# A change to a kernel

A Trainium2 kernel in raw Bass. Each change is traced through the code before it is run; then its result is given, and at the end why.

## The inputs

From the reference program:

~~~python
kernel_name = 'mk_sandwich_d1_jaxref_r4_c7c149'
~~~

The reference program's inputs, by name, type and shape:

~~~text
L0_attn_x: float32 [2, 4096, 256]
L0_attn_rms_w: float32 [256]
L0_attn_W_in: float32 [256, 1024]
L0_attn_conv_w: float32 [512, 1, 4]
L0_attn_conv_b: float32 [512]
L0_attn_W_x: float32 [512, 544]
L0_attn_W_dt: float32 [512, 512]
L0_attn_A_log: float32 [512, 16]
L0_attn_W_out: float32 [512, 256]
L0_ffn_router_w1: float32 [256, 128]
L0_ffn_router_w2: float32 [128, 16]
L0_ffn_w1: float32 [16, 256, 512]
L0_ffn_w2: float32 [16, 256, 512]
L0_ffn_w3: float32 [16, 512, 256]
~~~

## The kernel

This version passes the check below. Parts that the changes do not touch are left out, as marked.

~~~python
from contextlib import ExitStack
import concourse.bass as bass
from concourse import mybir
ALU = mybir.AluOpType
ACT = mybir.ActivationFunctionType
AX = mybir.AxisListType
F32 = mybir.dt.float32
U32 = mybir.dt.uint32
P = 128
T = 512
SUB = T // P
DM = 256
DI = 512
NS = 16
TAPS = 4
KC = DM // P
DC = DI // P
UNITS = 64
QUADS = UNITS // 4
EPS = 1e-5
# ... lines 21 to 23 left out
CAP = 64
FC = DFF // P
CW = DM + 4
AHEAD = 2
HALO = TAPS - 1
XW = T + HALO
# ... lines 30 to 55 stand in the diff
    if t == UNITS - 1:
        return t - 2
# ... lines 58 to 60 left out
def atleast(eng, sem, value):
    if isinstance(value, int) and value <= 0:
        return
    eng.wait_ge(sem, value)
def sandwich(nc, x, rms_w, W_in, conv_w, conv_b, W_x, W_dt, A_log, W_out, r_w1, r_w2, w1, w2, w3, out):
    B, S, _ = x.shape
    assert B == 2 and S % T == 0
    TILES = B * (S // T)
    xf = x.rearrange("b s d -> (b s) d")
    outf = out.rearrange("b s d -> (b s) d")
    hid_dram = nc.dram_tensor("hidden_scratch", [B * S, DM], F32, kind="Internal").ap()
    acc_dram = nc.dram_tensor("combine_scratch", [B * S, CW], F32, kind="Internal").ap()
    lg_dram = nc.dram_tensor("logits_scratch", [B * E, S], F32, kind="Internal").ap()
    bc_dram = nc.dram_tensor("bc_scratch", [2, 2, 4, 4, T], F32, kind="Internal").ap()
    tab_dram = nc.dram_tensor("token_table", [B * E * (P // (B * E)) * CAP, 1], U32, kind="Internal").ap()
    with ExitStack() as whole:
        def sem(name):
            return whole.enter_context(nc.semaphore(name))
        ident = whole.enter_context(nc.sbuf_tensor("ident", [P, P], F32))
# ... lines 80 to 83 left out
def scan_layers(nc, sem, TILES, S, ident, mhalf, xf, outf, rms_w, W_in, conv_w, conv_b, W_x, W_dt, A_log, W_out,
                r_w1, r_w2, hid_dram, acc_dram, lg_dram, bc_dram):
    with ExitStack() as ctx:
        def sb(name, shape, dt=F32):
            return ctx.enter_context(nc.sbuf_tensor(name, shape, dt))
        def ps(name, shape):
            return ctx.enter_context(nc.psum_tensor(name, shape, F32))
        pa = ps("pa", [P, 3, T])
        pb = ps("pb", [P, 2, T])
        py = ps("py", [P, T])
        pp = ps("pp", [P, T])
        po = ps("po", [P, T])
# ... lines 96 to 98 left out
        w_bc = sb("w_bc", [P, DC, 2 * NS])
        w_out = sb("w_out", [P, DC, DM])
        rw1 = sb("rw1", [P, KC, ROUTER])
        rw2 = sb("rw2", [P, E])
        cb = sb("cb", [P, DC])
        rms = sb("rms", [P, KC])
# ... lines 105 to 114 stand in the diff
        rs = sb("rs", [P, 2 * SUB])
        mean = sb("mean", [P, SUB])
        nm = sb("nm", [P, SUB])
        pad = sb("pad", [P, 1], U32)
        r1 = sb("r1", [P, 2, SUB])
# ... lines 120 to 126 stand in the diff
        c_rep = sb("c_rep", [P, 2, 4, T])
        bq = sb("bq", [P, 2, 4, T])
# ... lines 129 to 131 left out
        st2 = sb("st2", [P, SUB, 6])
        pad2 = sb("pad2", [P, 1], U32)
        mv2 = sb("mv2", [P, SUB, 2])
        var2 = sb("var2", [P, SUB])
# ... lines 136 to 146 stand in the diff
            sem("w_x_loaded"), sem("w_in_loaded"), sem("conv_loaded"), sem("w_dt_loaded"), sem("a_log_loaded"),
            sem("w_out_loaded"), sem("zeros_stored"))
        s_id, s_const, s_sel, s_zero, s_win, s_nega = (
# ... lines 150 to 154 left out
        s_bd, s_bp = sem("even_inputs_ready"), sem("odd_inputs_ready")
        s_hc, s_sum, s_gate = sem("hc_ready"), sem("y_summed"), sem("y_gated")
        d_x, s_st, s_pw, s_nm, s_xn = (sem("x_loaded"), sem("stats_step"), sem("rstd_ready"), sem("mean_scaled"),
                                       sem("x_normalised"))
# ... lines 159 to 168 stand in the diff
        s_z2, s_x1, d_x1, s_hid, d_hid = (sem("z_normalised"), sem("x1_ready"), sem("x1_stored"), sem("hid_ready"),
                                          sem("hid_stored"))
        s_ht, s_hte, s_rh, s_raw, s_rs, s_w2, s_lg, d_lg = (
            sem("ht_bank"), sem("ht_copied"), sem("router_hidden"), sem("router_copied"), sem("router_silu"),
            sem("logits_bank"), sem("logits_ready"), sem("logits_stored"))
        def rows(i, par):
            if isinstance(i, int):
                return par * S + (i // 2) * T
            return (i - par) * (T // 2) + par * S
# ... lines 178 to 187 left out
        with nc.Block() as block:
            @block.sync
            def _(sp):
                def settled(*values):
                    for value in values:
                        if not isinstance(value, int):
                            sp.compute_val(value)
# ... lines 195 to 210 stand in the diff
                        atleast(sp, s_hc, QUADS * (i - 1))
                        for r in range(4):
# ... lines 213 to 234 stand in the diff
                def post(t, j, par):
                    if t == POST["store_x1"]:
                        sp.wait_ge(s_x1, j + 1)
# ... lines 238 to 244 stand in the diff
                            sp.compute_val(col * 4)
                        sp.wait_ge(s_lg, j + 1)
                        sp.dma_start(lg_dram[par * E:(par + 1) * E, bass.ds(col, T)], ht[0:E, 1, :]).then_inc(d_lg, 16)
                def step(i, par, has_late, has_prev, has_cur, has_next, has_second):
                    for t in range(UNITS):
# ... lines 250 to 257 left out
                        if has_prev:
                            post(t, i - 1, 1 - par)
# ... lines 260 to 266 stand in the diff
                sp.dma_start(cwb, conv_w.rearrange("c o k -> (o c k)").unsqueeze(0).broadcast_to((P, DI * TAPS))).then_inc(d_conv, 16)
                sp.dma_start(cb[:], conv_b.rearrange("(c p) -> p c", p=P), allow_slow_non_contiguous=True).then_inc(d_conv, 16)
# ... lines 269 to 290 left out
            def _(pe):
                def sum_states(quad, i):
                    c, g = quad // 4, quad % 4
                    pe.wait_ge(s_hc, QUADS * i + quad + 1)
                    if g == 0:
                        atleast(pe, s_gate, DC * i + c)
                    for j in range(4):
                        mm = pe.matmul(py[32 * j:32 * j + 32, :], blk[:], h[:, quad % 4, j, :],
                                       start=(g == 0), stop=(g == 3), tile_position=(0, 32 * j))
# ... lines 300 to 306 stand in the diff
                            bank_free("turn", k)
                            for s in range(SUB):
                                mm = pe.transpose(pp[:, s * P:(s + 1) * P], xt[:, s, k * P:(k + 1) * P], ident[:])
                            mm.then_inc(s_pp, 1)
                    for m in range(DC):
                        for n, at in enumerate(PREP["pe_xs"][m]):
                            if t == at:
# ... lines 314 to 319 left out
                                if n == 3:
                                    mm.then_inc(s_pp, 1)
                        if t == PREP["pe_res"][m]:
                            bank_free("res", m)
                            for k in range(KC):
# ... lines 325 to 336 stand in the diff
                                if n == 0:
                                    bank_free("dt", c)
                                for k in (2 * n, 2 * n + 1):
                                    mm = pe.matmul(pp[:], w_dtx[:, k, c * P:(c + 1) * P], xs[:, k, :],
# ... lines 341 to 353 stand in the diff
                            if step == 0:
                                pe.wait_ge(s_gate, DC * j + DC)
                                atleast(pe, s_raw, j)
# ... lines 357 to 362 left out
                            if step % 4 == 3:
                                mm.then_inc(s_wo, 1)
                    for k, at in enumerate(POST["pe_ht"]):
                        if t == at:
                            pe.wait_ge(s_hid, j + 1)
# ... lines 368 to 373 stand in the diff
                                mm = pe.transpose(po[:, s * P:(s + 1) * P], hid[:, s, k * P:(k + 1) * P], ident[:])
                            mm.then_inc(s_ht, 1)
                    for k in range(KC):
                        if t == POST["pe_w1"][k]:
# ... lines 378 to 382 left out
                def logits(j, last):
                    pe.wait_ge(s_rs, j + 1)
                    if last:
                        pe.wait_ge(s_raw, j + 1)
                    else:
                        pe.wait_ge(s_z, 2 * (j + 1) + 2)
# ... lines 389 to 410 stand in the diff
                    if t == PREP["pe_xs"][0][0]:
                        pe.wait_ge(s_win, 2)
                    if t == PREP["pe_xs"][DC - 1][-1] + 1:
# ... lines 414 to 430 left out
                        for j in range(4):
                            for r in range(4):
                                mm = pe.matmul(py[32 * r:32 * r + 32, 16 * j:16 * j + 16], ident[:, 32 * j:32 * j + 32],
                                               a_nat[:].rearrange("p c (g r) -> p r c g", r=4)[:, r],
                                               start=True, stop=True, tile_position=(0, 32 * r))
# ... lines 436 to 442 stand in the diff
                pe.wait_ge(d_wout, 48)
                all_steps(pe, step)
# ... lines 445 to 450 stand in the diff
                            ins = act.activation(xt[:, s, :], xt[:, s, :], ACT.Identity, scale=rs[:, SUB + s:SUB + s + 1],
                                                 bias=nm[:, s:s + 1])
                        ins.then_inc(s_xn, 1)
                def prep(t, i, par):
                    def filled(name, k=0):
                        act.wait_ge(s_pp, NU * i + use(name, k) + 1)
                        return pp[:]
                    for k in range(KC):
                        if t == PREP["act_turn"][k]:
# ... lines 460 to 470 stand in the diff
                            full = filled("xs", m)
                            atleast(act, s_u, DC * i)
                            act.activation(xs[:, m, :], full, ACT.Identity, bias=cb[:, m:m + 1]).then_inc(s_free, 1)
                        if t == PREP["act_res"][m]:
                            full = filled("res", m)
# ... lines 476 to 492 stand in the diff
                    for c in range(DC):
                        if t == PREP["abs"][c]:
                            full = filled("dt", c)
                            atleast(act, d_rep[c], REP_DMAS * i)
                            act.activation(du[:, c, 1, :], full, ACT.Abs).then_inc(s_abs, 1)
                        if t == PREP["exp"][c]:
                            act.wait_ge(s_abs, DC * i + c + 1)
# ... lines 500 to 513 stand in the diff
                            ins = act.activation(z[:, s, :], z[:, s, :], ACT.Identity, scale=rs2[:, s:s + 1],
                                                 bias=nm2[:, s:s + 1])
                        ins.then_inc(s_z2, 1)
                    if t == POST["hid"]:
# ... lines 518 to 523 stand in the diff
                        ins.then_inc(s_hid, 1)
                    for k, at in enumerate(POST["act_ht"]):
                        if t == at:
                            act.wait_ge(s_ht, 2 * j + k + 1)
                            if k == 0:
                                atleast(act, d_lg, 16 * j)
                                atleast(act, s_w2, j)
                            act.copy(ht[:, k, :], po[:]).then_inc(s_hte, 1)
                    if t == POST["raw"]:
                        act.wait_ge(s_rh, j + 1)
                        act.copy(ht[:, 0, :], po[:]).then_inc(s_raw, 1)
                    if t == POST["silu"]:
                        act.wait_ge(s_raw, j + 1)
                        act.activation(ht[:, 0, :], ht[:, 0, :], ACT.Silu).then_inc(s_rs, 1)
                    if t == POST["act_lg"]:
                        act.wait_ge(s_w2, j + 1)
                        act.copy(ht[0:E, 1, :], po[0:E, :]).then_inc(s_lg, 1)
# ... lines 541 to 547 left out
                def step(i, par, has_late, has_prev, has_cur, has_next, has_second):
                    for t in range(UNITS):
# ... lines 550 to 553 left out
                        if has_cur:
                            prep(UNITS + t, i, par)
                        if has_next:
                            prep(t, i + 1, 1 - par)
# ... lines 558 to 573 stand in the diff
                            act.wait_ge(s_wxt, 1 + j)
                            act.copy(wxt[:, j, :], pa[:, j % 2, :]).then_inc(s_wxc, 1)
# ... lines 576 to 588 left out
            def _(v):
                def head(t, i):
                    if t == 0:
# ... lines 592 to 594 left out
                        ins.then_inc(s_st, 1)
                    if t == 1:
                        v.wait_ge(s_st, 3 * i + 1)
                        v.memset(pad[:], 0)
# ... lines 599 to 610 stand in the diff
                        if t == PREP["o1"][c]:
                            v.wait_ge(s_sp, n + 1)
                            v.scalar_tensor_tensor(out=du[:, c, 0, :], in0=pp[:], scalar=0.0, in1=du[:, c, 1, :],
                                                   op0=ALU.max, op1=ALU.add).then_inc(s_free, 1)
# ... lines 615 to 625 stand in the diff
                            ins = v.bn_stats(st2[:, s, :], src[:, s, :])
                        ins.then_inc(s_dp, 1)
                    if at == 1:
                        v.wait_ge(s_dp, 6 * j + base + 1)
                        v.memset(pad2[:], 0)
# ... lines 631 to 641 stand in the diff
                            v.wait_ge(s_wo, 2 * j + half + 1)
                            if half == 0:
                                v.wait_ge(d_xo, 16 * (j + 1))
                                v.wait_ge(s_r1, j + 1)
                                atleast(v, d_x1, 16 * j)
                                atleast(v, s_hid, j)
                            for s in (2 * half, 2 * half + 1):
                                ins = v.scalar_tensor_tensor(out=z[:, s, :], in0=xo[:, s, :], scalar=r1[:, par, s:s + 1],
# ... lines 650 to 656 stand in the diff
                            stats(z, 0, j, k)
                        if t == POST["stats"][1] + k:
                            if k == 0:
                                v.wait_ge(s_x1, j + 1)
                            stats(z, 3, j, k)
                def inputs(quad, i):
# ... lines 663 to 681 stand in the diff
                    v.tensor_tensor_scan(h[:, quad % 4, t % 4, :], pa[:, decay_bank(t), :], bq[:, quad % 2, t % 4, :],
                                         carry[:, par, t:t + 1], ALU.mult, ALU.add).then_inc(s_scan, 1)
                def save(quad, i, par):
                    v.wait_ge(s_scan, UNITS * i + 4 * quad + 4)
# ... lines 686 to 691 left out
                def step(i, par, has_late, has_prev, has_cur, has_next, has_second):
                    for t in range(UNITS):
                        if has_cur:
                            scan(t, i, par)
                        if t == 0 and has_prev:
# ... lines 697 to 706 stand in the diff
                        if has_next:
# ... lines 708 to 713 left out
                        if t % 16 == GATED_AT and t > 16 and has_cur:
                            gated(t // 16 - 1, i, par)
# ... lines 716 to 721 stand in the diff
                v.memset(zeros[:], 0.0).then_inc(s_zero, 1)
                v.memset(carry[:], 0.0).then_inc(s_const, 1)
# ... lines 724 to 730 left out
                for k in range(KC):
                    for tap in range(TAPS):
                        ins = v.tensor_tensor(w_c[:, k, tap, :], w_c[:, k, HALO, :], taps[:, tap], ALU.mult)
                ins.then_inc(s_win, 1)
                for k in range(KC):
                    ins = v.tensor_scalar(w_res[:, k, :], w_res[:, k, :], rms[:, k:k + 1], None, ALU.mult)
# ... lines 737 to 745 stand in the diff
                    prep(t - UNITS, 1, 1)
                    head(t - HEAD_AT, 1)
                v.wait_ge(s_const, 3)
# ... lines 749 to 751 left out
            def _(pool):
                def head(t, i):
                    if t == 3:
# ... lines 755 to 757 left out
                        pool.tensor_tensor(rs[:], var[:], mhalf[:], ALU.pow).then_inc(s_pw, 1)
                        pool.wait_ge(s_pw, i + 1)
                        pool.tensor_tensor(nm[:], mean[:], rs[:, SUB:], ALU.mult).then_inc(s_nm, 1)
# ... lines 761 to 767 stand in the diff
                    for n, at in enumerate(POST["pow"]):
                        if t == at:
                            pool.wait_ge(s_dp, 6 * j + 3 * n + 3)
                            if n == 0:
                                atleast(pool, s_hid, j)
                            else:
                                pool.wait_ge(s_z2, j + 1)
                            pool.tensor_tensor(rs2[:], var2[:], mhalf[:, 0:SUB], ALU.pow).then_inc(s_pw2, 1)
                            pool.wait_ge(s_pw2, 2 * j + n + 1)
# ... lines 777 to 783 stand in the diff
                        pool.wait_ge(d_rep[c], REP_DMAS * (i + 1))
                    if quad == 1:
                        pool.wait_ge(d_brep, BC_DMAS * (i + 1))
                    atleast(pool, s_scan, UNITS * i + 4 * quad - 4)
                    pool.tensor_tensor(bq[:, 1], rep[:, c % 2, :, 1, :],
                                       b_rep[:, g // 2, :].unsqueeze(1).broadcast_to((P, 4, T)), ALU.mult).then_inc(s_bp, 1)
                def states(quad, i, par):
                    if quad == 0:
                        pool.wait_ge(d_crep, BC_DMAS * (i + 1))
                    pool.wait_ge(s_carry, QUADS * i + quad + 1)
                    pool.tensor_tensor(h[:, quad % 4], h[:, quad % 4],
# ... lines 795 to 801 stand in the diff
                        elif t % 4 == 0 and t > 0 and has_cur:
                            states(t // 4 - 1, i, par)
                        if has_late:
# ... lines 805 to 826 left out
def experts(nc, sem, B, S, ident, mhalf, outf, w1, w2, w3, hid_dram, acc_dram, lg_dram, tab_dram):
# ... lines 828 to 831 left out
    RING = 8
    GROUP = 4
    TAKEN = -3.0e38
    with ExitStack() as ctx:
        def sb(name, shape, dt=F32):
            return ctx.enter_context(nc.sbuf_tensor(name, shape, dt))
        def ps(name, shape):
            return ctx.enter_context(nc.psum_tensor(name, shape, F32))
# ... lines 840 to 848 left out
        second = sb("second", [P, 1])
# ... lines 850 to 886 left out
        d_lg, s_k, s_ka, s_kt = sem("lg_loaded"), sem("selection_step"), sem("selection_exp"), sem("selection_spread")
# ... lines 888 to 1185 left out
~~~

## The check

Each version is built for the chip and then run in the instruction-level simulator with its race detector on. The run must end, and the outputs must be finite and agree with the reference within bounds. A version can fail by a data race, a semaphore race, a deadlock, NaN or inf, wrong values, a read of memory that it has not written, or a refusal by the build. The simulator fills memory that was never written with NaN and refuses most reads of bytes that still belong to an earlier tile.

## Change 1, to the kernel above

~~~diff
--- before.py
+++ after.py
@@ -30,26 +30,31 @@
 REP_DMAS = 16 * 16
 BC_DMAS = 4 * 16
 PREP = dict(
-    pe_turn=(-12, -11), act_turn=(-12, -11), halo=-10,
-    pe_xs=((-10, -9, -8, -7), (-6, -5, -4, -3), (0, 1, 2, 3), (4, 5, 6, 7)), act_xs=(-6, -2, 4, 8), silu=9,
-    pe_bc=11, act_bc=12, store_bc=13, load_c=14, load_b=60, sel=(55, 56),
-    pe_dt=((13, 14), (18, 19), (23, 24), (36, 37)), abs=(15, 20, 25, 38), exp=(16, 21, 26, 39), o1=(17, 22, 27, 40),
-    pe_res=(27, 29, 31, 33), act_res=(29, 31, 33, 35), keep_r=24,
-    ln=41, s=(42, 44, 46, 48), o2=(43, 45, 47, 49), o3=(44, 46, 48, 50), u=(45, 47, 49, 51), rep=(51, 63, 79, 95))
+    pe_turn=(-21, -19), act_turn=(-20, -18), halo=-17,
+    pe_xs=((-17, -16, -15, -14), (-12, -11, -10, -9), (-7, -6, -5, -4), (-2, -1, 0, 1)), act_xs=(-12, -7, -2, 3), silu_x=4,
+    pe_bc=(6, 7), act_bc=9, store_bc=10, load_c=11, load_b=60, sel=(58, 55, 111, 115),
+    pe_dt=((10, 11), (16, 17), (22, 23), (36, 37)), abs=(13, 18, 25, 39), exp=(14, 19, 26, 40), o1=(15, 21, 27, 41),
+    pe_res=(28, 30, 32, 34), act_res=(30, 32, 34, 36), silu_g=84, keep_r=24,
+    ln=44, s=(47, 49, 51, 53), o2=(48, 50, 52, 54), o3=(49, 51, 53, 55), u=(50, 52, 54, 56), rep=(52, 63, 79, 95))
 FIRST_SLOT = PREP["pe_turn"][0]
 POST = dict(
     load=-13, pe_out=(9, 10, 11, 12, 15, 16, 19, 20), dve_z=(13, 21), stats=(23, 34), pow=(26, 37), z2=29, x1=31,
-    store_x1=34, hid=40, store_hid=42, pe_ht=(44, 46), act_ht=(45, 47), pe_w1=(49, 50), raw=51, silu=73, pe_w2=85,
-    act_lg=86, store_lg=87)
+    store_x1=34, hid=57, store_hid=59, pe_ht=(60, 62), act_ht=(61, 63), pe_w1=(65, 66), raw=68, silu=84, pe_w2=86,
+    act_lg=88, store_lg=89)
 HEAD_AT = 30
 SUM_AFTER = 10
 GATED_AT = 8
+VECTOR_QUADS = (0, 2, 4, 6, 8, 10, 12, 13, 14, 15)
+POOL_QUADS = (1, 3, 5, 7, 9, 11)
+NV, NP = len(VECTOR_QUADS), len(POOL_QUADS)
+SPREADS = ((0, 0, 0), (2, 1, 2), (1, 0, 13), (3, 0, 15))
 USES = ([("turn", k) for k in range(KC)] + [("xs", m) for m in range(DC)] + [("bc", 0)] + [("dt", c) for c in range(3)]
         + [("res", m) for m in range(DC)] + [("dt", 3)])
 NU = len(USES)
-NFREE = NU + DC
 def use(name, k=0):
     return USES.index((name, k))
+def made_by(quads, quad):
+    return sum(q < quad for q in quads)
 def decay_bank(t):
     return 1 if t == UNITS - 1 else t % 3
 def bank_before(t):
@@ -105,10 +110,12 @@
         a_nat = sb("a_nat", [P, DC, NS])
         neg_a = sb("neg_a", [P, UNITS])
         blk = sb("blk", [P, 32])
-        sel_b = sb("sel_b", [2 * NS, 2, P])
+        sel_b = sb("sel_b", [4 * NS, 4, P])
         zeros = sb("zeros", [P, CW])
         xt = sb("xt", [P, SUB, DM])
-        mid = sb("mid", [P, KC * XW + SUB * DM])
+        xnt = sb("xnt", [P, KC, XW])
+        xo = sb("xo", [P, SUB, DM])
+        eps = sb("eps", [P, 2])
         st = sb("st", [P, SUB, 6])
         mv = sb("mv", [P, SUB, 2])
         var = sb("var", [P, 2 * SUB])
@@ -120,7 +127,7 @@
         halo = sb("halo", [P, 2, KC, HALO])
         xs = sb("xs", [P, DC, T])
         gate = sb("gate", [P, 2, DC, T])
-        bc = sb("bc", [2 * NS, T])
+        bc = sb("bc", [4 * NS, T])
         du = sb("du", [P, DC, 2, T])
         rep = sb("rep", [P, 2, 4, 2, T])
         b_rep = sb("b_rep", [P, 2, T])
@@ -136,11 +143,10 @@
         mean2 = sb("mean2", [P, SUB])
         rs2 = sb("rs2", [P, SUB])
         nm2 = sb("nm2", [P, SUB])
-        hid = sb("hid", [P, SUB, DM])
-        ht = sb("ht", [P, KC, T])
-        xnt = mid[:, 0:KC * XW].rearrange("p (k t) -> p k t", k=KC)
-        xo = mid[:, KC * XW:].rearrange("p (s d) -> p s d", s=SUB)
-        logs = mid[:, 0:DC * T].rearrange("p (c t) -> p c t", c=DC)
+        late = sb("late", [P, DC * T])
+        hid = late[:, 0:SUB * DM].rearrange("p (s d) -> p s d", s=SUB)
+        ht = late[:, SUB * DM:].rearrange("p (k t) -> p k t", k=KC)
+        logs = late[:].rearrange("p (c t) -> p c t", c=DC)
         wxs, wxt, wdt = h[:, 0], h[:, 1], h[:, 2]
         cwb = h[:, 3].rearrange("p q t -> p (q t)")
         d_wx, d_win, d_conv, d_wdt, d_alog, d_wout, d_zero = (
@@ -159,10 +165,11 @@
         s_r1, s_halo = sem("r1_kept"), sem("halo_kept")
         s_pp, s_free = sem("prep_bank_full"), sem("prep_bank_free")
         s_xs, s_sg = sem("xs_ready"), sem("gate_ready")
-        d_bcs, d_crep, d_brep, s_brep = sem("bc_stored"), sem("c_loaded"), sem("b_loaded"), sem("b_spread")
+        d_bcs, d_crep, d_brep, s_brep = (sem("bc_stored"), sem("c_loaded"), sem("b_loaded"),
+                                         [sem(f"b_spread_{n}") for n in range(len(SPREADS))])
         s_abs, s_sp, s_o1, s_ln, s_s, s_o2 = (sem("softplus_abs"), sem("softplus_exp"), sem("softplus_head"),
                                               sem("softplus_ln"), sem("softplus_sum"), sem("softplus_rest"))
-        s_u = sem("u_ready")
+        s_dt, s_u = sem("dt_ready"), sem("u_ready")
         d_rep = [sem(f"rep_loaded_{c}") for c in range(DC)]
         d_xo, s_wo, s_z, s_dp, s_pw2, s_nm2 = (sem("xo_loaded"), sem("out_product"), sem("z_ready"), sem("post_step"),
                                                sem("post_rstd"), sem("post_mean_scaled"))
@@ -195,16 +202,13 @@
                 def load_x(i, par):
                     atleast(sp, s_pp, NU * (i - 1) + KC)
                     sp.dma_start(xt[:], xf[bass.ds(rows(i, par), T), :].rearrange("(s p) d -> p s d", p=P)).then_inc(d_x, 16)
-                def load_xo(i, par, next_tile):
-                    settled(DC * (i + 2), i)
-                    if next_tile:
-                        sp.wait_ge(s_o2, DC * (i + 2))
+                def load_xo(i, par):
                     atleast(sp, s_x1, i)
-                    sp.dma_start(xo, xf[bass.ds(rows(i, par), T), :].rearrange("(s p) d -> p s d", p=P)).then_inc(d_xo, 16)
+                    sp.dma_start(xo[:], xf[bass.ds(rows(i, par), T), :].rearrange("(s p) d -> p s d", p=P)).then_inc(d_xo, 16)
                 def prep(t, i, par):
                     if t == PREP["store_bc"]:
-                        sp.wait_ge(s_free, NFREE * i + use("bc") + 1)
-                        sp.dma_start(bc_dram[par].rearrange("w g r t -> (w g r) t"), bc[:]).then_inc(d_bcs, 16)
+                        sp.wait_ge(s_free, NU * i + use("bc") + 1)
+                        sp.dma_start(bc_dram[par].rearrange("w g r t -> (w g r) t"), bc[32 * par:32 * par + 32, :]).then_inc(d_bcs, 16)
                     if t == PREP["load_c"]:
                         settled(16 * (i + 1), QUADS * (i - 1))
                         sp.wait_ge(d_bcs, 16 * (i + 1))
@@ -213,22 +217,22 @@
                             sp.dma_start(c_rep[32 * r:32 * r + 32, par],
                                          bc_dram[par, 1, :, r, :].unsqueeze(0).broadcast_to((32, 4, T))).then_inc(d_crep, 16)
                     if t == PREP["load_b"]:
-                        atleast(sp, s_bp, 8 * i)
+                        atleast(sp, s_bp, NP * i)
                         for r in range(4):
                             sp.dma_start(b_rep[32 * r:32 * r + 32],
                                          bc_dram[par, 0, 1::2, r, :].unsqueeze(0).broadcast_to((32, 2, T))).then_inc(d_brep, 16)
                     for c in range(DC):
                         if t == PREP["rep"][c]:
                             ready = DC * i + c + 1
-                            used, made = ((UNITS * (i - 1) + 16 * (c + 2) + 16, 8 * (i - 1) + 2 * (c + 2) + 2) if c < 2 else
-                                          (UNITS * i + 16 * (c - 2) + 16, 8 * i + 2 * (c - 2) + 2))
-                            filled = NFREE * i + NU + c + 1
-                            settled(ready, filled, used, made)
-                            sp.wait_ge(s_free, filled)
+                            tile, quad = (i - 1, 4 * (c + 2) + 4) if c < 2 else (i, 4 * (c - 2) + 4)
+                            used, even, odd = (UNITS * tile + 4 * quad, NV * tile + made_by(VECTOR_QUADS, quad),
+                                               NP * tile + made_by(POOL_QUADS, quad))
+                            settled(ready, used, even, odd)
+                            sp.wait_ge(s_dt, ready)
                             sp.wait_ge(s_u, ready)
                             atleast(sp, s_exp, used)
-                            atleast(sp, s_bd, made)
-                            atleast(sp, s_bp, made)
+                            atleast(sp, s_bd, even)
+                            atleast(sp, s_bp, odd)
                             for r in range(4):
                                 for j in range(4):
                                     sp.dma_start(rep[32 * r:32 * r + 32, c % 2, j], du[32 * j:32 * j + 32, c]).then_inc(d_rep[c], 16)
@@ -238,7 +242,7 @@
                         sp.dma_start(outf[bass.ds(rows(j, par), T), :].rearrange("(s p) d -> p s d", p=P), z[:]).then_inc(d_x1, 16)
                     if t == POST["store_hid"]:
                         sp.wait_ge(s_hid, j + 1)
-                        sp.dma_start(hid_dram[bass.ds(rows(j, par), T), :].rearrange("(s p) d -> p s d", p=P), hid[:]).then_inc(d_hid, 16)
+                        sp.dma_start(hid_dram[bass.ds(rows(j, par), T), :].rearrange("(s p) d -> p s d", p=P), hid).then_inc(d_hid, 16)
                     if t == POST["store_lg"]:
                         col = (j // 2) * T if isinstance(j, int) else (j - par) * (T // 2)
                         if not isinstance(j, int):
@@ -260,7 +264,7 @@
                         if has_second and t == 2:
                             load_x(i + 2, par)
                         if has_cur and t == UNITS + POST["load"]:
-                            load_xo(i, par, has_next)
+                            load_xo(i, par)
                 load_x(0, 0)
                 sp.dma_start(rms[:], rms_w.rearrange("(c p) -> p c", p=P), allow_slow_non_contiguous=True).then_inc(d_win, 16)
                 sp.dma_start(w_c[:, :, HALO, :], W_in[:, 0:DI].rearrange("(c p) j -> p c j", p=P)).then_inc(d_win, 16)
@@ -300,7 +304,7 @@
                     mm.then_inc(s_sum, 1)
                 def prep(t, i, par):
                     def bank_free(name, k=0):
-                        atleast(pe, s_free, NFREE * i + use(name, k))
+                        atleast(pe, s_free, NU * i + use(name, k))
                     for k in range(KC):
                         if t == PREP["pe_turn"][k]:
                             pe.wait_ge(s_xn, i + 1)
@@ -325,12 +329,16 @@
                                 mm = pe.matmul(pp[:], w_res[:, k, m * P:(m + 1) * P], xnt[:, k, HALO:],
                                                start=(k == 0), stop=(k == KC - 1))
                             mm.then_inc(s_pp, 1)
-                    if t == PREP["pe_bc"]:
-                        pe.wait_ge(s_xs, i + 1)
-                        bank_free("bc")
-                        for k in range(DC):
-                            mm = pe.matmul(pp[0:2 * NS, :], w_bc[:, k, :], xs[:, k, :], start=(k == 0), stop=(k == DC - 1))
-                        mm.then_inc(s_pp, 1)
+                    for n, at in enumerate(PREP["pe_bc"]):
+                        if t == at:
+                            if n == 0:
+                                pe.wait_ge(s_xs, i + 1)
+                                bank_free("bc")
+                            for k in (2 * n, 2 * n + 1):
+                                mm = pe.matmul(pp[32 * par:32 * par + 32, :], w_bc[:, k, :], xs[:, k, :], start=(k == 0),
+                                               stop=(k == DC - 1), tile_position=(0, 32 * par))
+                            if n == 1:
+                                mm.then_inc(s_pp, 1)
                     for c in range(DC):
                         for n, at in enumerate(PREP["pe_dt"][c]):
                             if t == at:
@@ -341,13 +349,18 @@
                                                    start=(k == 0), stop=(k == DC - 1))
                                 if n == 1:
                                     mm.then_inc(s_pp, 1)
-                    for k in range(2):
-                        if t == PREP["sel"][k]:
-                            if k == 0:
-                                atleast(pe, s_bd, 8 * i)
-                                pe.wait_ge(s_free, NFREE * i + use("bc") + 1)
-                            pe.matmul(pb[:, k, :], sel_b[:, k, :], bc[:], start=True, stop=True).then_inc(s_brep, 1)
-                def post(t, j, par):
+                    for n, (g, bank, quad) in enumerate(SPREADS):
+                        if t == PREP["sel"][n]:
+                            if n == 0:
+                                pe.wait_ge(s_free, NU * i + use("bc") + 1)
+                            if n < 2:
+                                atleast(pe, s_bd, NV * (i - 1) + made_by(VECTOR_QUADS, 16 - n))
+                            else:
+                                pe.wait_ge(s_bd, NV * i + made_by(VECTOR_QUADS, quad - 1 if n == 2 else quad - 1))
+                            b = 32 * par
+                            pe.matmul(pb[:, bank, :], sel_b[b:b + 32, g, :], bc[b:b + 32, :], start=True, stop=True,
+                                      tile_position=(b, 0)).then_inc(s_brep[n], 1)
+                def post(t, j, par, second):
                     for step in range(8):
                         if t == POST["pe_out"][step]:
                             half = step // 4
@@ -368,6 +381,8 @@
                             if k == 0:
                                 pe.wait_ge(s_z, 2 * j + 2)
                                 atleast(pe, s_lg, j)
+                                if second:
+                                    pe.wait_ge(s_dt, DC * (j + 3))
                             else:
                                 pe.wait_ge(s_hte, 2 * j + 1)
                             for s in range(SUB):
@@ -389,22 +404,24 @@
                     pe.matmul(po[0:E, :], rw2[:], ht[:, 0, :], start=True, stop=True).then_inc(s_w2, 1)
                 def step(i, par, has_late, has_prev, has_cur, has_next, has_second):
                     for t in range(UNITS):
-                        if has_late and t == POST["pe_w2"] - UNITS:
-                            logits(i - 2, not has_prev)
+                        if t % 4 == SUM_AFTER % 4:
+                            quad = (t - SUM_AFTER) // 4
+                            if quad < 0 and has_prev:
+                                sum_states(QUADS + quad, i - 1)
+                            elif quad >= 0 and has_cur:
+                                sum_states(quad, i)
+                        if has_late:
+                            post(UNITS + t, i - 2, par, has_cur)
+                            if t == POST["pe_w2"] - UNITS:
+                                logits(i - 2, not has_prev)
                         if has_cur:
                             prep(UNITS + t, i, par)
                         if has_next:
                             prep(t, i + 1, 1 - par)
                         if has_second:
                             prep(t - UNITS, i + 2, par)
-                        if t % 4 == SUM_AFTER % 4:
-                            quad = (t - SUM_AFTER) // 4
-                            if quad < 0 and has_prev:
-                                sum_states(QUADS + quad, i - 1)
-                            elif quad >= 0 and has_cur:
-                                sum_states(quad, i)
                         if has_prev:
-                            post(t, i - 1, 1 - par)
+                            post(t, i - 1, 1 - par, has_next)
                 pe.wait_ge(s_id, 3)
                 pe.wait_ge(s_win, 1)
                 for t in range(FIRST_SLOT, UNITS):
@@ -436,7 +453,7 @@
                         mm.then_inc(s_arow, 1)
                         pe.wait_ge(s_sel, 1)
                         pe.wait_ge(s_wpc, DC)
-                    if t == PREP["sel"][0]:
+                    if t == PREP["sel"][1]:
                         pe.wait_ge(s_sel, 2)
                     prep(t, 0, 0)
                     prep(t - UNITS, 1, 1)
@@ -445,6 +462,12 @@
             @block.scalar
             def _(act):
                 def head(t, i):
+                    if t == 2:
+                        act.wait_ge(s_st, 3 * i + 2)
+                        atleast(act, s_nm, i)
+                        act.activation(mean[:], mv[:, :, 0], ACT.Identity, scale=-1.0)
+                        act.activation(var[:, 0:SUB], mv[:, :, 1], ACT.Identity, bias=eps[:, 0:1])
+                        act.activation(var[:, SUB:], mv[:, :, 1], ACT.Identity, scale=1.0 + EPS, bias=eps[:, 1:2]).then_inc(s_st, 1)
                     if t == 8:
                         act.wait_ge(s_nm, i + 1)
                         for s in range(SUB):
@@ -460,11 +483,10 @@
                             full = filled("turn", k)
                             if k == 0:
                                 atleast(act, s_halo, i - 1)
-                                atleast(act, s_o2, DC * i)
                                 act.copy(xnt[:, :, 0:HALO], halo[:, par])
                             act.copy(xnt[:, k, HALO:], full).then_inc(s_free, 1)
                     if t == PREP["halo"]:
-                        act.wait_ge(s_free, NFREE * i + KC)
+                        act.wait_ge(s_free, NU * i + KC)
                         act.copy(halo[:, par], xnt[:, :, T:]).then_inc(s_halo, 1)
                     for m in range(DC):
                         if t == PREP["act_xs"][m]:
@@ -476,17 +498,18 @@
                             if m == 0:
                                 atleast(act, s_wo, 2 * (i - 1))
                             act.copy(gate[:, par, m, :], full).then_inc(s_free, 1)
-                    if t == PREP["silu"]:
-                        act.wait_ge(s_free, NFREE * i + use("xs", DC - 1) + 1)
+                    if t == PREP["silu_x"]:
+                        act.wait_ge(s_free, NU * i + use("xs", DC - 1) + 1)
                         act.activation(xs[:], xs[:], ACT.Silu).then_inc(s_xs, 1)
-                    if t == PREP["silu"] + UNITS:
-                        act.wait_ge(s_free, NFREE * i + use("res", DC - 1) + 1)
+                    if t == PREP["silu_g"]:
+                        act.wait_ge(s_free, NU * i + use("res", DC - 1) + 1)
                         act.activation(gate[:, par], gate[:, par], ACT.Silu).then_inc(s_sg, 1)
                     if t == PREP["act_bc"]:
                         act.wait_ge(s_pp, NU * i + use("bc") + 1)
                         atleast(act, d_bcs, 16 * i)
-                        atleast(act, s_brep, 2 * i)
-                        act.copy(bc[:], pp[0:2 * NS, :]).then_inc(s_free, 1)
+                        for n in range(len(SPREADS)):
+                            atleast(act, s_brep[n], i - 1)
+                        act.copy(bc[32 * par:32 * par + 32, :], pp[32 * par:32 * par + 32, :]).then_inc(s_free, 1)
                     if t == PREP["keep_r"]:
                         atleast(act, s_z, 2 * (i - 1))
                         act.copy(r1[:, par, :], rs[:, 0:SUB]).then_inc(s_r1, 1)
@@ -500,14 +523,24 @@
                             act.activation(du[:, c, 1, :], du[:, c, 1, :], ACT.Exp, scale=-1.0).then_inc(s_sp, 1)
                     if t == PREP["ln"]:
                         act.wait_ge(s_sp, DC * i + DC)
-                        act.wait_ge(s_pp, NU * i + NU)
-                        atleast(act, s_x1, i - 1)
+                        atleast(act, d_hid, 16 * (i - 2))
+                        atleast(act, s_ht, 2 * (i - 2))
+                        atleast(act, d_lg, 16 * (i - 2))
                         act.activation(logs, du[:, :, 1, :], ACT.Ln, bias=1.0).then_inc(s_ln, 1)
                     for c in range(DC):
                         if t == PREP["s"][c]:
-                            act.wait_ge(s_free, NFREE * i + NU + c)
-                            act.activation(pp[:], du[:, c, 1, :], ACT.Identity, bias=1.0).then_inc(s_s, 1)
-                def post(t, j, par):
+                            if c == 0:
+                                atleast(act, s_z, 2 * (i - 1))
+                                atleast(act, s_lg, i - 2)
+                            atleast(act, s_dt, DC * i + c)
+                            act.activation(po[:], du[:, c, 1, :], ACT.Identity, bias=1.0).then_inc(s_s, 1)
+                def post(t, j, par, second):
+                    for n in range(2):
+                        if t == POST["stats"][n] + 2:
+                            act.wait_ge(s_dp, 6 * j + 3 * n + 2)
+                            atleast(act, s_nm2, 2 * j + n)
+                            act.activation(mean2[:], mv2[:, :, 0], ACT.Identity, scale=-1.0)
+                            act.activation(var2[:], mv2[:, :, 1], ACT.Identity, bias=eps[:, 0:1]).then_inc(s_dp, 1)
                     if t == POST["z2"]:
                         act.wait_ge(s_nm2, 2 * j + 1)
                         for s in range(SUB):
@@ -518,6 +551,8 @@
                         act.wait_ge(s_nm2, 2 * j + 2)
                         atleast(act, d_hid, 16 * j)
                         atleast(act, s_ht, 2 * j)
+                        if second:
+                            act.wait_ge(s_o2, DC * (j + 3))
                         for s in range(SUB):
                             ins = act.activation(hid[:, s, :], z[:, s, :], ACT.Identity, scale=rs2[:, s:s + 1],
                                                  bias=nm2[:, s:s + 1])
@@ -558,16 +593,17 @@
                         if has_second:
                             prep(t - UNITS, i + 2, par)
                         if has_late:
-                            post(UNITS + t, i - 2, par)
+                            post(UNITS + t, i - 2, par, has_cur)
                         if has_second:
                             head(t - HEAD_AT, i + 2)
                         if has_prev:
-                            post(t, i - 1, 1 - par)
+                            post(t, i - 1, 1 - par, has_next)
+                act.wait_ge(s_const, 2)
                 for t in range(UNITS - HEAD_AT):
                     head(t, 0)
                 act.wait_ge(d_conv, 32)
                 for t in range(FIRST_SLOT, UNITS):
-                    if t == PREP["silu"] + 1:
+                    if t == PREP["silu_x"] + 1:
                         act.wait_ge(d_alog, 16)
                         act.activation(a_nat[:], a_nat[:], ACT.Exp).then_inc(s_nega, 1)
                         for j in range(DC):
@@ -599,12 +635,6 @@
                         for s in range(SUB):
                             ins = v.bn_aggr(mv[:, s, :], st[:, s, :])
                         ins.then_inc(s_st, 1)
-                    if t == 2:
-                        v.wait_ge(s_st, 3 * i + 2)
-                        atleast(v, s_nm, i)
-                        v.tensor_scalar(mean[:], mv[:, :, 0], -1.0, None, ALU.mult)
-                        v.tensor_scalar(var[:, 0:SUB], mv[:, :, 1], EPS, None, ALU.add)
-                        v.tensor_scalar(var[:, SUB:], mv[:, :, 1], 1.0 + EPS, EPS * EPS, ALU.mult, ALU.add).then_inc(s_st, 1)
                 def prep(t, i, par):
                     for c in range(DC):
                         n = DC * i + c
@@ -615,11 +645,11 @@
                         if t == PREP["o2"][c]:
                             v.wait_ge(s_s, n + 1)
                             v.wait_ge(s_ln, i + 1)
-                            v.scalar_tensor_tensor(out=pp[:], in0=pp[:], scalar=-1.0, in1=logs[:, c, :],
+                            v.scalar_tensor_tensor(out=po[:], in0=po[:], scalar=-1.0, in1=logs[:, c, :],
                                                    op0=ALU.add, op1=ALU.subtract).then_inc(s_o2, 1)
                         if t == PREP["o3"][c]:
                             v.wait_ge(s_o2, n + 1)
-                            v.tensor_tensor(du[:, c, 0, :], du[:, c, 0, :], pp[:], ALU.subtract).then_inc(s_free, 1)
+                            v.tensor_tensor(du[:, c, 0, :], du[:, c, 0, :], po[:], ALU.subtract).then_inc(s_dt, 1)
                 def stats(src, base, j, at):
                     if at == 0:
                         for s in range(SUB):
@@ -631,11 +661,6 @@
                         for s in range(SUB):
                             ins = v.bn_aggr(mv2[:, s, :], st2[:, s, :])
                         ins.then_inc(s_dp, 1)
-                    if at == 2:
-                        v.wait_ge(s_dp, 6 * j + base + 2)
-                        atleast(v, s_nm2, 2 * j + base // 3)
-                        v.tensor_scalar(mean2[:], mv2[:, :, 0], -1.0, None, ALU.mult)
-                        v.tensor_scalar(var2[:], mv2[:, :, 1], EPS, None, ALU.add).then_inc(s_dp, 1)
                 def post(t, j, par):
                     for half, at in enumerate(POST["dve_z"]):
                         if t == at:
@@ -650,7 +675,7 @@
                                                              in1=po[:, (s % 2) * DM:(s % 2 + 1) * DM], op0=ALU.mult,
                                                              op1=ALU.add)
                             ins.then_inc(s_z, 1)
-                    for k in range(3):
+                    for k in range(2):
                         if t == POST["stats"][0] + k:
                             if k == 0:
                                 v.wait_ge(s_z, 2 * j + 2)
@@ -663,19 +688,22 @@
                     c, g = quad // 4, quad % 4
                     if g == 0:
                         v.wait_ge(d_rep[c], REP_DMAS * (i + 1))
-                    if quad == 0:
-                        v.wait_ge(s_brep, 2 * (i + 1))
+                    for n, (group, bank, first) in enumerate(SPREADS):
+                        if group == g:
+                            pb_bank = bank
+                            if quad == first:
+                                v.wait_ge(s_brep[n], i + 1)
                     atleast(v, s_scan, UNITS * i + 4 * quad - 4)
-                    v.tensor_tensor(bq[:, 0], rep[:, c % 2, :, 1, :], pb[:, g // 2, :].unsqueeze(1).broadcast_to((P, 4, T)),
-                                    ALU.mult).then_inc(s_bd, 1)
+                    v.tensor_tensor(bq[:, quad % 2], rep[:, c % 2, :, 1, :],
+                                    pb[:, pb_bank, :].unsqueeze(1).broadcast_to((P, 4, T)), ALU.mult).then_inc(s_bd, 1)
                 def scan(t, i, par):
                     quad = t // 4
                     v.wait_ge(s_exp, UNITS * i + t + 1)
                     if t % 4 == 0:
-                        if quad % 2 == 0:
-                            v.wait_ge(s_bd, 8 * i + quad // 2 + 1)
+                        if quad in VECTOR_QUADS:
+                            v.wait_ge(s_bd, NV * i + made_by(VECTOR_QUADS, quad) + 1)
                         else:
-                            v.wait_ge(s_bp, 8 * i + quad // 2 + 1)
+                            v.wait_ge(s_bp, NP * i + made_by(POOL_QUADS, quad) + 1)
                         atleast(v, s_sum, QUADS * i + quad - 3)
                     if t == 0:
                         atleast(v, s_carry, QUADS * (i - 1))
@@ -697,10 +725,11 @@
                             save(QUADS - 1, i - 1, 1 - par)
                         elif t % 4 == 0 and t > 0 and has_cur:
                             save(t // 4 - 1, i, par)
-                        if t % 8 == 5:
-                            if t + 3 < UNITS and has_cur:
-                                inputs(t // 4 + 1, i)
-                            elif t + 3 == UNITS and has_next:
+                        if t % 4 == 1:
+                            quad = t // 4 + 1
+                            if quad < QUADS and has_cur and quad in VECTOR_QUADS:
+                                inputs(quad, i)
+                            elif quad == QUADS and has_next:
                                 inputs(0, i + 1)
                         if has_cur:
                             prep(UNITS + t, i, par)
@@ -716,6 +745,8 @@
                         if has_prev:
                             post(t, i - 1, 1 - par)
                 v.memset(mhalf[:], -0.5).then_inc(s_const, 1)
+                v.memset(eps[:, 0:1], EPS)
+                v.memset(eps[:, 1:2], EPS * EPS)
                 v.memset(halo[:], 0.0).then_inc(s_const, 1)
                 for t in range(UNITS - HEAD_AT):
                     head(t, 0)
@@ -737,9 +768,11 @@
                 ins.then_inc(s_win, 1)
                 v.wait_ge(s_id, 3)
                 v.tensor_reduce(blk[:], ident[:].rearrange("p (k r) -> p r k", r=32), AX.X, ALU.add).then_inc(s_sel, 1)
-                for k in range(2):
-                    ins = v.tensor_copy(sel_b[:, k, :].rearrange("p (r d) -> p r d", r=4),
-                                        ident[0:2 * NS, 8 * k:8 * k + 4].unsqueeze(2).broadcast_to((2 * NS, 4, 32)))
+                for g in range(4):
+                    for b in range(2):
+                        ins = v.tensor_copy(sel_b[32 * b:32 * b + 32, g, :].rearrange("p (r d) -> p r d", r=4),
+                                            ident[32 * b:32 * b + 32, 32 * b + 4 * g:32 * b + 4 * g + 4].unsqueeze(2)
+                                            .broadcast_to((2 * NS, 4, 32)))
                 ins.then_inc(s_sel, 1)
                 for t in range(FIRST_SLOT, UNITS):
                     prep(t, 0, 0)
@@ -761,7 +794,7 @@
                 def prep(t, i, par):
                     for c in range(DC):
                         if t == PREP["u"][c]:
-                            pool.wait_ge(s_free, NFREE * i + NU + c + 1)
+                            pool.wait_ge(s_dt, DC * i + c + 1)
                             pool.wait_ge(s_xs, i + 1)
                             pool.tensor_tensor(du[:, c, 1, :], du[:, c, 0, :], xs[:, c, :], ALU.mult).then_inc(s_u, 1)
                 def post(t, j, par):
@@ -777,7 +810,7 @@
                             pool.tensor_tensor(nm2[:], mean2[:], rs2[:], ALU.mult).then_inc(s_nm2, 1)
                     if t == POST["x1"]:
                         pool.wait_ge(s_z2, j + 1)
-                        pool.tensor_tensor(z[:], z[:], xo, ALU.add).then_inc(s_x1, 1)
+                        pool.tensor_tensor(z[:], z[:], xo[:], ALU.add).then_inc(s_x1, 1)
                 def inputs(quad, i):
                     c, g = quad // 4, quad % 4
                     if g == 1:
@@ -795,7 +828,7 @@
                                        c_rep[:, par, quad % 4, :].unsqueeze(1).broadcast_to((P, 4, T)), ALU.mult).then_inc(s_hc, 1)
                 def step(i, par, has_late, has_prev, has_cur, has_next, has_second):
                     for t in range(UNITS):
-                        if t % 8 == 0 and has_cur:
+                        if t % 8 == 0 and t // 4 + 1 in POOL_QUADS and has_cur:
                             inputs(t // 4 + 1, i)
                         if t == 0 and has_prev:
                             states(QUADS - 1, i - 1, 1 - par)
~~~

### Trace

1. The diff in order.
 - PREP and POST slots move. `VECTOR_QUADS` (10), `POOL_QUADS` (6), `SPREADS` and `made_by` are added, and `NFREE` becomes `NU`.
 - `sel_b` and `bc` grow to 64 partitions. `mid` splits into `xnt` and `xo`, and `eps` is new. `hid`, `ht` and `logs` now share `late`.
 - `s_brep` becomes four semaphores, and `s_dt` takes over the o3 increment.
 - SP: `load_xo` loses its `s_o2` wait, and the `rep` loads wait on `s_dt` and the new counts.
 - PE: `pe_bc` splits into two slots with a column tile. Four spreads are written into `pb`, `sum_states` moves earlier in the step, and `pe_ht` gains an `s_dt` wait.
 - ACT: takes over the third step of the head and post statistics. The softplus sum moves from `pp` to `po`, and `ln` waits change.
 - DVE: `o2` and `o3` use `po`, and `inputs` serves ten quads from `pb`.
 - Pool: `u` waits on `s_dt`, and only the quads in `POOL_QUADS` are built there.

2. Third step of the head statistics on ACT. DVE raises `s_st` twice (t 0 and 1), and ACT's `act.wait_ge(s_st, 3 * i + 2)` is followed by the third increment. `atleast(act, s_nm, i)` covers the previous reader of `mean`. `eps` is written between the `mhalf` memset and the `halo` memset. ACT waits `s_const` for 2, the `halo` increment, which follows both `eps` memsets on DVE's FIFO. This closes.

3. `late` overlay. `logs` is written at `ln` (44) for tile i after `d_hid` 16*(i-2), `s_ht` 2*(i-2) and `d_lg` 16*(i-2), which covers tiles 0 to i-3. Can tile i-2's `hid` come before `logs` is consumed? With j = i-2, `if second: act.wait_ge(s_o2, DC * (j + 3))` is 4*(i+1), meaning all four `o2` of tile i. The `hid` slot (57) follows `ln` (44) on ACT. For `logs` of tile i, tile i-3's late users finish by post slot 89, which is slot 25 of the step in which tile i's `ln` runs at slot 44. This closes.

4. `po` overlay. `s` for tile i waits `s_z` 2*(i-1) and `s_lg` i-2, and then `s_dt` DC*i+c before each reuse. So out-products of tiles up to i-2 have been read, and the logits of tiles up to i-3 copied. `pe_ht` for j waits `s_dt` DC*(j+3), after the fourth `o3` of tile j+2. Each handoff of `po` has a wait.

5. `bc` and the row tiles. `bc[32 * par:...]` is written from `pp[32 * par:...]`, with the product at column tile 32*par. The spread reads 32 rows at partition 0 or 32 with `tile_position=(b, 0)`. `sel_b` is filled on both halves for g 0..3. These match the start partitions, as the Trainium skill asks of a tile position.

6. Quad counts. DVE quads are 0,2,4,6,8,10,12,13,14,15, so `s_bd` values within a tile are 1..10 in that order. Pool has 1,3,5,7,9,11. DVE builds quad q at t = 4*(q-1)+1: quad 12 at t = 45, 13 at 49, 14 at 53, 15 at 57, and quad 0 of the next tile at 61. The scan's `NV * i + made_by(...) + 1` is 7 for quad 12 and 8 for 13. Correct.

7. `pb` banks by reader. Group 0 (quads 0,4,8,12) reads bank 0. Group 2 (quads 2,6,10,14) reads bank 1. Group 1 on DVE is quad 13 alone, bank 0. Group 3 on DVE is quad 15 alone, bank 0. Bank 0 therefore holds B group 0 until quad 12 is built, then group 1 for quad 13, then group 3 for quad 15.

8. Spreads n=0 and n=1. n=0 waits NV*(i-1)+made_by(16) = 10*i, every DVE quad of the previous tile, quad 15 included. n=1 waits NV*(i-1)+made_by(15) = NV*(i-1)+9, quad 14 included, the last reader of bank 1. Both close.

9. Spread n=3. `made_by(VECTOR_QUADS, quad - 1)` with quad 15 is made_by(14) = 8: quads 0,2,4,6,8,10,12,13. Quad 13 is the last reader of bank 0 before group 3. This closes.

10. Spread n=2. The expression reads `quad - 1 if n == 2 else quad - 1`, so with quad 13 it is made_by(12). The members below 12 are 0,2,4,6,8,10, giving 6. The PE waits `s_bd >= 10*i + 6`, met when quad 10 is built at DVE t = 37. Quad 12 raises `s_bd` to 7, and it reads `pb[:, 0, :]`. The matmul writes `pb[:, 0, :]`. Does the count cover quad 12? It does not.

11. Does any other wait order quad 12's read before that matmul? The slot is 111, which is t = 47 in step i, `prep(UNITS + t, i, par)`. PE's latest waits before it:
 - `sum_states` at t = 46, quad (46-10)/4 = 9, on `s_hc` 16*i+10. Pool's `states(9)` runs at t = 40 after DVE's `save(9)` at t = 40, before DVE's t = 45.
 - The turn for tile i+2 at t = 43 and 45, on `s_xn` and `s_free`. ACT's copy at t = 44 supplies the latter, and ACT's decay work is gated at most by scans a few units back.
 - `s_gate` waits concern quads 8 and below.
 None of these comes from DVE after `inputs(12)`, which follows `scan(45)`. In the final tile, where no later `prep` exists, only `sum_states` remains.

12. Effect. The matmul overwrites bank 0 with group 1 while DVE may still be reading group 0 for quad 12, or before it does. DVE's quad 13 waits `s_brep[2]`, but nothing makes quad 12 precede the increment. The Trainium skill also says that a TensorE write and a VectorE read in one bank and quadrant collide, and that hardware does not arbitrate. The repeat is present for every tile, beginning with i = 0 (wait value 6).

13. Remaining places. `xnt` and `xo` no longer alias `logs`, so their dropped `s_o2` waits guarded nothing left. The `rep` reuse counts for c = 2, i = 0: quad 4, made_by 2 and 2, matching quads 0,2 and 1,3. `load_b` waits NP*i, all Pool products of earlier tiles. All close.

14. Weighing. The unordered pair is PE's third spread into `pb` bank 0 against DVE's `inputs(12)` reading it. It exists on every tile, whatever the timing, so a detector that follows semaphores should flag it in the first tile, before any comparison of values. If timing separates the pair badly, quad 12's products would also be wrong, but that would appear later. The forecast is a data race on PSUM.

Verdict before the run: it fails with a data race (chance of passing: 4 in 100).

### Result

The version deadlocked.

~~~text
DeadlockException: Deadlock detected!
simulate(): machine quiescent with 42 timeline(s) still parked — deadlock:
  core 0 I-1043: parked on SemWait { wait: SyncWait { sync_type: semaphore, id: 134, ant_name: Some("prep_bank_free"), wait_mode: sem_ge_imm, wait_value: Some(18), wait_reg: None }, receive_overhead_ns: 29 }
  core 0 I-134: parked on SemWait { wait: SyncWait { sync_type: semaphore, id: 134, ant_name: Some("prep_bank_free"), wait_mode: sem_ge_imm, wait_value: Some(22), wait_reg: None }, receive_overhead_ns: 0 }
  core 0 I-2556: parked on SemWait { wait: SyncWait { sync_type: semaphore, id: 151, ant_name: Some("u_ready"), wait_mode: sem_ge_imm, wait_value: Some(4), wait_reg: None }, receive_overhead_ns: 8 }
[cut]
~~~

## Trying a fix

With NU = 15, the waits for 18 and 22 fit PE's second xs product and SP's store_bc of tile 1. The u_ready wait for 4 fits `atleast(act, s_u, DC * i)` there; instruction owners are unnamed and the message is cut. The change puts tile 1's act_xs[0] at -12, prologue slot 52, but tile 0's s[3] at 53. ACT therefore waits for the fourth u before issuing the sum that o2[3], o3[3] and that u need. s_u stops at 3. A repair must protect xs[:, m] only from its own last readers. u[m] suffices: its o2 follows ln, hence all four dt products, so PE has finished reading xs. Moving slots would disturb more handoffs. Steps 10 and 11 already found the separate missing quad 12 wait, mended too.

~~~diff
--- before.py
+++ after.py
@@ -357,5 +357,5 @@
                                 atleast(pe, s_bd, NV * (i - 1) + made_by(VECTOR_QUADS, 16 - n))
                             else:
-                                pe.wait_ge(s_bd, NV * i + made_by(VECTOR_QUADS, quad - 1 if n == 2 else quad - 1))
+                                pe.wait_ge(s_bd, NV * i + made_by(VECTOR_QUADS, quad if n == 2 else quad - 1))
                             b = 32 * par
                             pe.matmul(pb[:, bank, :], sel_b[b:b + 32, g, :], bc[b:b + 32, :], start=True, stop=True,
@@ -492,5 +492,5 @@
                         if t == PREP["act_xs"][m]:
                             full = filled("xs", m)
-                            atleast(act, s_u, DC * i)
+                            atleast(act, s_u, DC * (i - 1) + m + 1)
                             act.activation(xs[:, m, :], full, ACT.Identity, bias=cb[:, m:m + 1]).then_inc(s_free, 1)
                         if t == PREP["act_res"][m]:
~~~

ACT at slot 52 now needs only u[0], whose sum is at 47; slots 57, 62 and 67 need u[1], u[2] and u[3], all issued earlier. Spread n=2 waits for 7 products, met at t = 45 before its t = 47; quad 13 follows at 49, so no new cycle appears. The risks are left-out readers of xs and a further race that the early deadlock hid. The printed handoffs close, which favours a pass. Chance of passing: 77 in 100.

The patched version passed the check.

The run confirms that the `s_u` cycle is gone and shows no further fault; the patched version was not run on a chip. Both patched lines went in together, so the pass does not prove either alone. The new `s_u` line cures the deadlock and keeps every moved slot. The new `s_bd` line adds the missing order and gives up only the spread's freedom to run before quad 12's product. The safety of the shorter `xs` wait still rests on left-out lines not reading `xs`.

## Why change 1 failed

The Trainium skill's PSUM page states that ScalarE's queue is strict FIFO, and that rule decides the case: a wait in that queue cannot be met through an instruction behind it. Before the change `s[3]` stood at slot 48, `u[3]` at 51 and the next tile's first `act_xs` at 58. A chip would hang too, because the same FIFO order holds there.

The patched `s_bd` line follows another rule: a bank may be overwritten by another engine, in a quadrant that is read, only once a wait, direct or through a chain of waits, or a barrier orders the write after the last reader there. The old split gave the odd quads to Pool through `b_rep`, so `pb` held one group per bank and was refilled once a tile, behind `8 * i`.

The trace in hindsight. No step visited the moved slots against the unchanged line `atleast(act, s_u, DC * i)`. Step 1 says "PREP and POST slots move" and does not set them against the `s_u` wait, and step 13 passes over that line under "Remaining places". Step 4 followed `s` into `po` and ended "Each handoff of `po` has a wait", without asking whether those waits can be met in ScalarE's queue order. Setting `act_xs[0]` = -12 + 64 = 52 beside `s[3]` = 53 would have shown the cycle.

Steps 10 to 12 found a real second fault by reading alone: `made_by` of 12 is 6, so quad 12's read of bank 0 is not counted. No run showed that race, because ScalarE and the PE stop in the opening loop, long before slot 111; the patched version counts 7. Step 14 ranked the race first without comparing slots 52 and 111. Its claim that a detector should flag the race in the first tile is false, since the PE never issues that spread. Step 11's remark that ScalarE's decay work is gated a few units back quotes no line.

To carry over. When a change shifts slots in a software-pipelined schedule, convert each moved wait to the earlier tile's slots and check that, on a strict FIFO engine, every instruction of that same engine that the wait depends on is issued before it, unchanged wait lines included.
